# A change to a kernel

A Trainium2 kernel in raw Bass. Each change is traced through the code before it is run; then its result is given, and at the end why.

## The inputs

From the reference program:

~~~python
kernel_name = 'mk_xattn_ffn_d4_seqx_r8_f832e8'
~~~

The reference program's inputs, by name, type and shape:

~~~text
x: float32 [8, 256, 128]
ctx_768: float32 [8, 512, 96]
L0_xattn_Wq: float32 [128, 128]
L0_xattn_bq: float32 [128]
L0_xattn_Wk: float32 [96, 128]
L0_xattn_bk: float32 [128]
L0_xattn_Wv: float32 [96, 128]
L0_xattn_bv: float32 [128]
L0_xattn_Wo: float32 [128, 128]
L0_xattn_bo: float32 [128]
L0_xattn_ln_gamma: float32 [128]
L0_xattn_ln_beta: float32 [128]
L0_ffn_ln_g: float32 [128]
L0_ffn_ln_b: float32 [128]
L0_ffn_rW: float32 [128, 8]
L0_ffn_rb: float32 [8]
L0_ffn_W1: float32 [8, 128, 256]
L0_ffn_b1: float32 [8, 256]
L0_ffn_W2: float32 [8, 256, 128]
L0_ffn_b2: float32 [8, 128]
L1_xattn_W_d2v: float32 [128, 96]
L1_xattn_b_d2v: float32 [128]
L1_xattn_W_img: float32 [128, 128]
L1_xattn_b_img: float32 [128]
L1_xattn_W_txt: float32 [128, 128]
L1_xattn_b_txt: float32 [128]
L1_xattn_W_att0: float32 [64, 128]
L1_xattn_b_att0: float32 [64]
L1_xattn_W_att1: float32 [64, 128]
L1_xattn_b_att1: float32 [64]
L1_xattn_W_f1: float32 [512, 256]
L1_xattn_b_f1: float32 [512]
L1_xattn_W_f2: float32 [128, 512]
L1_xattn_b_f2: float32 [128]
L1_ffn_ln_g: float32 [128]
L1_ffn_ln_b: float32 [128]
L1_ffn_attn_w: float32 [128, 128]
L1_ffn_attn_b: float32 [128]
L1_ffn_gate_w: float32 [128, 8]
L1_ffn_w1: float32 [8, 128, 512]
L1_ffn_b1: float32 [8, 512]
L1_ffn_w2: float32 [8, 512, 128]
L1_ffn_b2: float32 [8, 128]
L1_ffn_next_w: float32 [128, 128]
L1_ffn_next_b: float32 [128]
L2_xattn_Wq: float32 [128, 512]
L2_xattn_Wk: float32 [96, 512]
L2_xattn_Wv: float32 [96, 512]
L2_xattn_Wo: float32 [512, 128]
L2_xattn_bo: float32 [128]
L2_ffn_W_Q: float32 [128, 128]
L2_ffn_W_K: float32 [128, 128]
L2_ffn_W_O: float32 [128, 128]
L2_ffn_W_inv: float32 [128, 128]
L2_ffn_V_fwd: float32 [8, 128, 64]
L2_ffn_W_fwd: float32 [8, 128, 64]
L2_ffn_U_fwd: float32 [8, 128, 64]
L2_ffn_b_fwd: float32 [8, 128]
L2_ffn_V_inv: float32 [8, 128, 64]
L2_ffn_W_inv_exp: float32 [8, 128, 64]
L2_ffn_U_inv: float32 [8, 128, 64]
L2_ffn_b_inv: float32 [8, 128]
L2_ffn_router_w1: float32 [128, 128]
L2_ffn_router_b1: float32 [128]
L2_ffn_router_w2: float32 [8, 128]
L2_ffn_router_b2: float32 [8]
L2_ffn_alpha_bi: float32 []
L2_ffn_expert_bias: float32 [8]
L3_xattn_Wq: float32 [128, 1024]
L3_xattn_Wk: float32 [96, 1024]
L3_xattn_Wv: float32 [96, 1024]
L3_xattn_Wo: float32 [1024, 128]
L3_xattn_bo: float32 [128]
L3_ffn_Wr: float32 [128, 8]
L3_ffn_br: float32 [8]
L3_ffn_W1: float32 [8, 128, 128]
L3_ffn_b1: float32 [8, 128]
L3_ffn_W2: float32 [8, 128, 128]
L3_ffn_b2: float32 [8, 128]
~~~

## The kernel

This version passes the check below. Parts that the changes do not touch are left out, as marked.

~~~python
from collections import namedtuple
from contextlib import ExitStack
import concourse.bass as bass
import numpy as np
from concourse import mybir
F32 = mybir.dt.float32
F32R = mybir.dt.float32r
BF16 = mybir.dt.bfloat16
I32 = mybir.dt.int32
ALU = mybir.AluOpType
ACT = mybir.ActivationFunctionType
AX = mybir.AxisListType
P = 128
B, T, D = 8, 256, 128
S, DC = 512, 96
N = B * T
TILES = N // P
TPB = T // P
KT = S // P
EPS = 1e-5
# ... lines 21 to 26 left out
C_SEL = C_INVN + TPB
# ... lines 28 to 42 left out
    def __init__(self, engine, sem, per_turn=0):
        self.engine, self.sem, self.per_turn = engine, sem, per_turn
# ... lines 45 to 67 left out
    def sems(self, names):
        return namedtuple("Semaphores", names)(*[self.sem(n) for n in names])
# ... lines 70 to 82 left out
    for first, end in runs:
        e.sem_clear(range(first, end))
def wait(e, sem, count):
    if not isinstance(count, int) or count > 0:
        e.wait_ge(sem, count)
def keep_busy(e, g, out, times):
    for _ in range(times):
        e.matmul(out[:, 0:P], g.ident, g.ident, start=True, stop=True)
# ... lines 91 to 100 left out
        self.g, self.tiles, self.twice = g, tiles, twice
# ... lines 102 to 104 left out
        self.stats = s.sb("ln_stats", [P, tiles, 6])
        self.mv = s.sb("ln_mean_var", [P, tiles, 2])
        self.held = s.sb("ln_held", [P, 1])
        self.var = s.sb("ln_var_eps", [P, tiles])
# ... lines 109 to 112 left out
        self.var_ready = s.sem("var_ready")
        self.rstd_ready = s.sem("rstd_ready")
# ... lines 115 to 137 left out
    def gpsimd(self, e, b):
        for n in range(self.norms):
            e.wait_ge(self.var_ready, self.norms * b + n + 1)
            e.tensor_tensor(self.rstd[:, :], self.var[:, :], self.g.neg_half[:, 0:self.tiles],
                            ALU.pow).then_inc(self.rstd_ready, 1)
    def tensor(self, e, b, out):
        e.wait_ge(self.z_ready, self.tiles * (b + 1))
        for i in range(self.tiles):
            last = e.transpose(out[:, i * P:(i + 1) * P], self.z[:, i, :], self.g.ident)
        last.then_inc(self.z_turned, 1)
class Ahead:
    def __init__(self, s, g, tiles, name="ahead", homes=None):
        self.g, self.tiles = g, tiles
        self.stats = s.sb(f"{name}_stats", [P, tiles, 6])
        self.mv = s.sb(f"{name}_mean_var", [P, tiles, 2])
        self.var = s.sb(f"{name}_var_eps", [P, tiles])
# ... lines 154 to 161 left out
        self.x_counted = s.sem(f"{name}_x_counted")
        self.neg_mean_ready = s.sem(f"{name}_neg_mean_ready")
        self.shift_ready = s.sem(f"{name}_shift_ready")
        self.var_ready = s.sem(f"{name}_var_ready")
        self.rstd_ready = s.sem(f"{name}_rstd_ready")
        self.z_ready = s.sem(f"{name}_z_ready")
        self.z_turned = s.sem(f"{name}_z_turned")
        self.z_kept = s.sem(f"{name}_z_kept")
        self.z_lo_ready = s.sem(f"{name}_z_lo_ready")
    def statistics(self, e, n, x, updated=None, count=0):
        if updated is not None:
            e.wait_ge(updated, count)
            e.memset(self.held[:, :], 0.0)
        for i in range(self.tiles):
            e.bn_stats(self.stats[:, i, :], x[i]).then_inc(self.x_counted, 1)
        e.wait_ge(self.x_counted, 2 * self.tiles * n + self.tiles)
        e.memset(self.held[:, :], 0.0)
        for i in range(self.tiles):
            e.bn_aggr(self.mv[:, i, :], self.stats[:, i, :]).then_inc(self.x_counted, 1)
        e.wait_ge(self.x_counted, 2 * self.tiles * n + 2 * self.tiles)
        e.tensor_scalar(self.var[:, :], self.mv[:, :, 1], EPS, None, ALU.add).then_inc(self.var_ready, 1)
    def gpsimd(self, e, n):
        e.wait_ge(self.var_ready, n + 1)
        e.tensor_tensor(self.rstd[:, :], self.var[:, :], self.g.neg_half[:, 0:self.tiles], ALU.pow).then_inc(self.rstd_ready, 1)
    def apply(self, e, n, x):
        e.wait_ge(self.rstd_ready, n + 1)
        for i in range(self.tiles):
            e.tensor_scalar(self.z[i], x[i], self.mv[:, i, 0:1], self.rstd[:, i:i + 1], ALU.subtract,
                            ALU.mult).then_inc(self.z_ready, 1)
    def negate_mean(self, e, n):
        e.tensor_scalar(self.neg_mean[:, :], self.mv[:, :, 0], -1.0, None, ALU.mult).then_inc(self.neg_mean_ready, 1)
    def shifts(self, e, n):
        e.wait_ge(self.neg_mean_ready, n + 1)
        e.wait_ge(self.rstd_ready, n + 1)
        e.tensor_tensor(self.shift[:, :], self.neg_mean[:, :], self.rstd[:, :], ALU.mult).then_inc(self.shift_ready, 1)
    def apply_scalar(self, e, n, x, tiles=None):
        e.wait_ge(self.shift_ready, n + 1)
        for i in tiles or range(self.tiles):
            e.activation(self.z[i], x[i], ACT.Identity, scale=self.rstd[:, i:i + 1],
                         bias=self.shift[:, i:i + 1]).then_inc(self.z_ready, 1)
    def tensor(self, e, n, out):
        e.wait_ge(self.z_ready, self.tiles * (n + 1))
        for i in range(self.tiles):
            last = e.transpose(out[:, i * P:(i + 1) * P], self.z[i], self.g.ident)
        last.then_inc(self.z_turned, 1)
# ... lines 207 to 237 left out
def l0_attention(nc, g, a):
    HEADS, HD = 16, 8
    GROUPS, GH = 4, 4
    STEPS = GROUPS * KT
    STACK = 4 * D
    with ExitStack() as ctx:
        s = Scope(nc, ctx, "l0a")
        front = Front(s, g)
        PARTS = 4
# ... lines 247 to 286 left out
        oT = s.sb("oT", [P, T])
        y, stats, mv, yvar, yrstd = g.l0_y.y, g.l0_y.stats, g.l0_y.mv, g.l0_y.var, g.l0_y.rstd
# ... lines 289 to 343 left out
        def _(e):
# ... lines 345 to 395 left out
            def update(b):
                per_batch = lambda ap: bcast(ap.unsqueeze(1), [P, TPB, D])
                xs = g.x[:, bass.ds(TPB * b, TPB), :]
                e.wait_ge(m.y_ready, TPB * b + TPB)
                e.tensor_tensor(y[:, :, :], y[:, :, :], per_batch(g.l0_gamma[:, :]), ALU.mult).then_inc(m.x_updated, 1)
                e.wait_ge(m.x_updated, 3 * b + 1)
                e.tensor_tensor(y[:, :, :], y[:, :, :], per_batch(g.l0_beta[:, :]), ALU.add).then_inc(m.x_updated, 1)
                e.wait_ge(m.x_updated, 3 * b + 2)
                e.tensor_tensor(xs, xs, y[:, :, :], ALU.add).then_inc(m.x_updated, 1)
# ... lines 405 to 419 left out
            def turn(b):
                before, after, after_that = parts(b)
# ... lines 422 to 468 left out
        def _(e):
            last_item = [None, None]
            def bank(n, kind, b, i=0):
                before = last_item[n % 2]
# ... lines 473 to 596 left out
            def between(b, n):
                before, after, after_that = parts(b)
# ... lines 599 to 622 left out
            def turn(b):
                before, after, _ = parts(b)
# ... lines 625 to 676 left out
        def _(e):
# ... lines 678 to 716 left out
            def turn(b):
                before, after, _ = parts(b)
# ... lines 719 to 746 left out
        def _(e):
# ... lines 748 to 886 left out
            def turn(b):
                before, after, after_that = parts(b)
# ... lines 889 to 978 left out
        self.stats = s.sb("y_stats", [P, TPB, 6])
        self.mv = s.sb("y_mean_var", [P, TPB, 2])
        self.var = s.sb("y_var", [P, TPB])
        self.rstd = s.sb("y_rstd", [P, TPB])
class FirstChunk:
    TILES = 4
    def __init__(self, s):
        CT = self.TILES
        self.w1_hi, self.w1_lo = s.sb("w1_hi", [P, E, 256], F32R), s.sb("w1_lo", [P, E, 256], F32R)
        self.stats = s.sb("stats", [P, CT, 6])
        self.mv = s.sb("mean_var", [P, CT, 2])
        self.var = s.sb("var_eps", [P, 2 * CT])
# ... lines 991 to 1013 left out
def l0_ffn(nc, g, a):
    HF = 256
    FT = HF // P
    CT = 4
# ... lines 1018 to 1033 left out
    with ExitStack() as ctx:
        s = Scope(nc, ctx, "l0f")
        first = g.l0_first
# ... lines 1037 to 1039 left out
        stats, mv, var, rstd, neg_mean = first.stats, first.mv, first.var, first.rstd, first.neg_mean
# ... lines 1041 to 1095 left out
        def _(e):
# ... lines 1097 to 1120 left out
            def end_attention():
                last = g.l0_y
                per_batch = lambda ap: bcast(ap.unsqueeze(1), [P, TPB, D])
                xs = g.x[:, TILES - TPB:TILES, :]
# ... lines 1125 to 1333 left out
        def _(e):
# ... lines 1335 to 1364 left out
            def base(c):
                wait(e, m.base_ready, 2 * c)
                wait(e, m.z_ready, CT * c)
                for t in range(CT):
                    xs = g.x[:, CT * c + t, :]
# ... lines 1370 to 1469 left out
        def _(e):
# ... lines 1471 to 1493 left out
            def statistics(c):
                if c == CHUNKS - 1:
                    e.wait_ge(m.last_updated, 3)
                for t in range(CT):
                    steps.add(e.bn_stats(stats[:, t, :], g.x[:, CT * c + t, :]))
                steps.settle()
                wait(e, m.z_ready, CT * (c - 1))
                for t in range(CT):
                    steps.add(e.bn_aggr(mv[:, t, :], stats[:, t, :]))
                steps.settle()
                wait(e, m.rstd_ready, c - 1)
                e.tensor_scalar(var[:, 0:CT], mv[:, :, 1], 1.0 + EPS, EPS * EPS, ALU.mult, ALU.add).then_inc(m.var_ready, 1)
                e.tensor_scalar(var[:, CT:2 * CT], mv[:, :, 1], EPS, None, ALU.add).then_inc(m.var_ready, 1)
                wait(e, m.base_ready, 2 * (c - 1))
                e.tensor_scalar(neg_mean[:, :], mv[:, :, 0], -1.0, None, ALU.mult).then_inc(m.neg_mean_ready, 1)
            def apply(c):
                e.wait_ge(m.rstd_ready, c)
                if c > 1:
                    e.wait_ge(m.aux_filled, aux_filled(c - 1, "z"))
                for t in range(CT):
                    e.tensor_scalar(z[:, t, :], g.x[:, CT * c + t, :], mv[:, t, 0:1], rstd[:, t:t + 1], ALU.subtract,
                                    ALU.mult).then_inc(m.z_ready, 1)
# ... lines 1516 to 1558 left out
            def finish(c):
                e.wait_ge(m.y_added, CT * E * (c + 1))
                e.wait_ge(m.x_based, CT * (c + 1))
                xs = g.x[:, CT * c:CT * (c + 1), :]
                e.tensor_tensor(xs, xs, acc[c % 2][:, :, :], ALU.add).then_inc(m.x_updated, 1)
            def add_last_to_x():
# ... lines 1565 to 1567 left out
                xs = g.x[:, CT * c:CT * (c + 1), :]
# ... lines 1569 to 1571 left out
                for t in range(CT):
                    xs = g.x[:, CT * c + t, :]
# ... lines 1574 to 1588 left out
            def scale_out(i, step, n):
                at = QW.index(n)
# ... lines 1591 to 1824 left out
class LastExperts:
    K = 2
    EARLY = B - 1
    def __init__(self, s, g, a):
        K = self.K
# ... lines 1830 to 1842 left out
    def w2(self, b, k):
        at = (b % 2 * self.K + k) * D
# ... lines 1845 to 1847 left out
    def load(self, sp, b):
        choice, at = (self.early, b) if b < self.EARLY else (self.final, 0)
        first, second = self.a["L3_ffn_W1"], self.a["L3_ffn_W2"]
        sp.wait_ge(choice.index_ready, 1)
        xs = [sp.value_load(choice.index_of(at, k), min_val=0, max_val=E - 1) for k in range(self.K)]
# ... lines 1853 to 1903 left out
    def gpsimd_bias(self, e, b):
        e.wait_ge(self.m.b2_kept, 1 if b < 4 else 2 if b < self.EARLY else 3)
        xs = self.x_of(b)
        e.tensor_tensor(xs, xs, bcast(self.b2[:, b, :].unsqueeze(1), [P, TPB, D]), ALU.add).then_inc(self.m.xe_biased, 1)
    def vector_update(self, e, b, src):
        e.wait_ge(self.m.xe_biased, b + 1)
        e.wait_ge(self.m.oe_ready, b + 1)
        xs = self.x_of(b)
        e.scalar_tensor_tensor(out=xs, in0=src[:, 0:T].rearrange("p (i d) -> p i d", d=D), scalar=1.0 / self.K, in1=xs,
                               op0=ALU.mult, op1=ALU.add).then_inc(self.m.xe_updated, 1)
def wide_attention(nc, g, name, HEADS, wq, wk, wv, wo, bo, last_tiles, last_tokens, a=None):
    HD = 64
    SCALE = HD ** -0.5
    C = HEADS // 2
    UNITS = 4
    AHEAD = 2
    (wq_hi, wq_lo), (wk_hi, wk_lo), (wv_hi, wv_lo) = wq, wk, wv
    z_hi, z_lo = g.z_hi, g.z_lo
    with ExitStack() as scope:
# ... lines 1923 to 1937 left out
        oT = g.arena[:, 2 * UNITS * S:2 * UNITS * S + C * T].rearrange("p (c t) -> p c t", t=T)
        ahead = Ahead(s, g, TPB)
# ... lines 1940 to 1965 left out
        def tiles_of(b):
            return [g.x[:, bass.ds(TPB * b + i, 1), :].squeeze(1) for i in range(TPB)]
# ... lines 1968 to 1986 left out
        def _(e):
# ... lines 1988 to 1997 left out
            def turn(b, side, more):
                xs = g.x[:, bass.ds(TPB * b, TPB), :]
# ... lines 2000 to 2035 left out
        def _(e):
            def project_q(b, c, side):
                n = C * b + c
                pair, tokens = slice(c * P, (c + 1) * P), bass.ds(b * T, T)
                wait(e, m.q_lo_ready, n)
                e.matmul(tps[0][:, 0:T], wq_hi[:, pair], z_hi[:, tokens], start=True, stop=False)
                e.matmul(tps[0][:, 0:T], wq_lo[:, pair], z_hi[:, tokens], start=False, stop=False)
                e.matmul(tps[0][:, 0:T], wq_hi[:, pair], z_lo[:, tokens], start=False, stop=True).then_inc(m.q_projected, 1)
            def project_k(b, c, side):
                n = C * b + c
                pair = slice(c * P, (c + 1) * P)
                wait(e, m.k_lo_ready, n)
                if c == 0:
                    e.wait_ge(m.c_lo_ready, b + 1)
                e.matmul(tps[1][:, :], wk_hi[:, pair], c_hi[side % SIDES][:, :], start=True, stop=False)
                e.matmul(tps[1][:, :], wk_lo[:, pair], c_hi[side % SIDES][:, :], start=False, stop=False)
                e.matmul(tps[1][:, :], wk_hi[:, pair], c_lo[side % SIDES][:, :], start=False, stop=True).then_inc(m.k_projected, 1)
            def project_v(b, c, side, out=None):
                out = work[1] if out is None else out
                half = slice(c // KT * 512, (c // KT + 1) * 512)
# ... lines 2056 to 2060 left out
                e.matmul(out[:, :], c_lo[side % SIDES][:, keys], wv_hi[:, half], start=False, stop=True).then_inc(m.v_projected, 1)
# ... lines 2062 to 2097 left out
            def weighted(b, c, side):
# ... lines 2099 to 2107 left out
                last.then_inc(m.o_ready, 1)
# ... lines 2109 to 2114 left out
            def join(b, i, out, pairs):
                e.wait_ge(m.o_kept, C * b + pairs.stop)
                for c in pairs:
                    last = e.matmul(out, oT[:, c, i * P:(i + 1) * P], wo[:, c, :], start=c == 0, stop=c == C - 1)
                return last
            def join_last(i, pairs):
                if i == 0 and pairs.start == 0:
                    e.wait_ge(m.q_lo_ready, C * B)
                    e.wait_ge(ahead.z_kept, B - 1)
# ... lines 2124 to 2129 left out
            def keep_warm(count):
                for i in range(count):
                    e.matmul(work[0][:, :], wq_hi[:, 0:P], z_hi[:, 0:512], start=True, stop=True)
            def turn(b, side, more):
                first = is_first(b)
                for c in range(C):
                    n = C * b + c
                    onward = c + AHEAD < C or more
                    on = (b, c + AHEAD, side) if c + AHEAD < C else (b + 1, c + AHEAD - C, 1 - side)
# ... lines 2139 to 2141 left out
                    if c == 0 and first:
                        scores(b, c)
                        project_q(0, 1, 0)
                        project_k(0, 1, 0)
# ... lines 2146 to 2148 left out
                    if c == 1 and first:
# ... lines 2150 to 2154 left out
                        project_q(0, 2, 0)
                        project_k(0, 2, 0)
                        for u in range(UNITS):
                            turned_in_cycle(b, c, turn_c, more, u)
                        project_q(0, 3, 0)
# ... lines 2160 to 2163 left out
                    if c == 2 and first:
                        e.wait_ge(m.v_kept, 4)
                        project_k(0, 3, 0)
                    if c == 2 and not first:
                        e.wait_ge(m.q_lo_ready, n + 2 if c + 1 < C or more else C * B)
                        for i in range(TPB):
                            last = join(b - 1, i, tps[0][:, i * P:(i + 1) * P], range(C))
                        last.then_inc(m.y_ready, 1)
                    weighted(*back)
                    if c == 3:
                        if onward:
                            turn_finished(b - 1, n - 1)
                        else:
                            e.wait_ge(m.q_lo_ready, C * B)
                            ahead.tensor(e, b - 1, tps[0])
                    if choosing and c == 4:
                        e.wait_ge(m.q_lo_ready, n + 2)
                        experts.early.tensor_scores(e, tps[0], g.zT[:, 0:(B - 1) * T:T])
                    if onward:
                        project_v(*on)
                        if choosing and c == 4:
# ... lines 2185 to 2195 stand in the diff
                    turned_in_cycle(b, c, turn_c, more, 0)
                    turned_in_cycle(b, c, turn_c, more, 1)
                    if choosing and c == 6:
                        e.wait_ge(m.k_lo_ready, C * B)
                        experts.early.tensor_turn(e, tps[1])
                    if closing and not experts:
                        join_last(0, range(0, C - 3))
                    if closing:
                        join_last(1, range(0, C - 3))
                    turned_in_cycle(b, c, turn_c, more, 2)
                    turned_in_cycle(b, c, turn_c, more, 3)
                    if c == 3 and first:
                        e.wait_ge(late.z_lo_ready, 1)
                        project_q(*on)
            project_q(0, 0, 0)
            keep_warm(2)
            project_k(0, 0, 0)
# ... lines 2213 to 2241 left out
            join_last(1, range(C - 1, C)).then_inc(m.y_ready, 1)
            if experts:
# ... lines 2244 to 2246 left out
                ahead.tensor(e, B - 1, bank(0))
                experts.tensor_hidden(e, 3, hidden_bank(3))
                e.wait_ge(ahead.z_kept, B)
# ... lines 2250 to 2265 left out
        def _(e):
            def keep_q(b, c):
# ... lines 2268 to 2270 left out
                e.activation(q_hi[c % 2][:, :], tps[0][:, 0:T], ACT.Copy, scale=SCALE).then_inc(m.q_hi_ready, 1)
            def keep_k(b, c):
# ... lines 2273 to 2275 left out
                e.activation(k_hi[c % 2][:, :], tps[1][:, :], ACT.Copy).then_inc(m.k_hi_ready, 1)
            def keep_v(b, c, side, src=work[1]):
                e.wait_ge(m.v_projected, C * b + c + 1)
                e.activation(values_of(side)[:, c % KT, c // KT * 512:(c // KT + 1) * 512], src[:, :], ACT.Copy).then_inc(m.v_kept, 1)
            def exps(b, c, u):
                n, at = C * b + c, slot(c, u)
# ... lines 2282 to 2284 left out
                e.activation(prob[at][:, :], scores_bank(b, c, u), ACT.Exp, bias=nmax[:, at:at + 1],
                             accum_out=rsum[:, at:at + 1]).then_inc(m.exp_ready, 1)
            def keep_turned(b, c, u, src):
                n = C * b + c
                e.wait_ge(m.turned, UNITS * n + u + 1)
                wait(e, m.o_ready, n - 1)
                e.activation(pT[c % 2][:, :, u % 2, u // 2 * P:u // 2 * P + P],
                             src[:, :].rearrange("p (t q) -> p t q", q=P), ACT.Copy).then_inc(m.pT_kept_act, 1)
            def keep_z(b, src):
                ahead.keep(e, b, g.zT[:, bass.ds(b * T, T)], src[:, 0:T])
            def turn(b, side, more):
                first = is_first(b)
                for c in range(C):
                    onward = c + AHEAD < C or more
                    on = (b, c + AHEAD, side) if c + AHEAD < C else (b + 1, c + AHEAD - C, 1 - side)
# ... lines 2300 to 2364 left out
        def _(e):
# ... lines 2366 to 2372 left out
            def maxima(b, c, i):
                at = slot(c, 2 * i)
# ... lines 2375 to 2378 left out
            def invert(b, c, i):
                at = slot(c, 2 * i)
# ... lines 2381 to 2391 left out
            def ahead_statistics(b):
                ahead.statistics(e, b, tiles_of(b), m.x_updated, TPB * (b + 1))
            def update(b, ys):
                e.wait_ge(m.x_biased, b + 1)
                e.wait_ge(m.y_ready, b + 1)
                for i in range(TPB):
                    xs = g.x[:, bass.ds(TPB * b + i, 1), :].squeeze(1)
                    e.tensor_tensor(xs, ys[i], xs, ALU.add).then_inc(m.x_updated, 1)
            def turn(b, side, more):
                first = is_first(b)
                for c in range(C):
                    onward = c + AHEAD < C or more
                    on = (b, c + AHEAD) if c + AHEAD < C else (b + 1, c + AHEAD - C)
# ... lines 2405 to 2500 left out
def l1_ffn(nc, g, a):
    FF = 512
    FT = FF // P
    MB = TILES // E
    PAIR = 2
    NT = PAIR * MB
    TURNS = E // PAIR
    W = MB * P
    HT = 4
    HID = 5
    HB = PAIR * FT // 2
# ... lines 2512 to 2514 left out
    with ExitStack() as ctx:
# ... lines 2516 to 2522 left out
        stats = s.sb("stats", [P, NT, 6])
        mv = s.sb("mean_var", [P, NT, 2])
        var = s.sb("var_eps", [P, 2 * NT])
# ... lines 2526 to 2537 left out
        ahead = Ahead(s, g, NT)
# ... lines 2539 to 2541 left out
        ops = s.ps("o")
# ... lines 2543 to 2692 left out
        def _(e):
# ... lines 2694 to 2705 left out
            def gelus(u, j):
                for f in range(FT):
                    n = j * FT + f
                    at = HB * u + n // 2
# ... lines 2710 to 2739 left out
        def _(e):
# ... lines 2741 to 2753 left out
            def statistics(u):
                e.wait_ge(m.x_fed, MB * (u + 1))
                for i, x in enumerate(expert_tiles(u)):
                    e.bn_stats(stats[:, i, :], x).then_inc(m.x_counted, 1)
                e.wait_ge(m.x_counted, 2 * NT * u + NT)
                for i in range(NT):
                    e.bn_aggr(mv[:, i, :], stats[:, i, :]).then_inc(m.x_counted, 1)
                e.wait_ge(m.x_counted, 2 * NT * (u + 1))
                wait(e, m.rstd_ready, 2 * u)
                e.tensor_scalar(var[:, NT:2 * NT], mv[:, :, 1], 1.0 + EPS, EPS * EPS, ALU.mult, ALU.add).then_inc(m.var_ready, 1)
                e.tensor_scalar(var[:, 0:NT], mv[:, :, 1], EPS, None, ALU.add).then_inc(m.var_ready, 1)
            def apply(u):
                x = expert_tiles(u)
                e.wait_ge(m.rstd_ready, 2 * u + 1)
                wait(e, m.z_turned, u - 1)
                for i in range(NT):
                    e.tensor_scalar(z[u % 2][:, i, :], x[i], mv[:, i, 0:1], rstd[:, NT + i:NT + i + 1], ALU.subtract,
                                    ALU.mult).then_inc(m.z_ready, 1)
                e.wait_ge(m.rstd_ready, 2 * u + 2)
                wait(e, m.xa_ready, u - 1)
                for i in range(NT):
                    e.tensor_scalar(inner[u % 2][:, i, :], x[i], mv[:, i, 0:1], rstd[:, i:i + 1], ALU.subtract,
                                    ALU.mult).then_inc(m.inner_ready, 1)
# ... lines 2777 to 2786 left out
            def update(u):
                e.wait_ge(m.og_ready, u + 1)
                for j in range(PAIR):
                    xs = x_e[:, PAIR * u + j, :, :]
                    e.tensor_tensor(xs, xs, og[:, j * MB:(j + 1) * MB, :], ALU.add).then_inc(m.x_updated, 1)
# ... lines 2792 to 2839 left out
def l2_ffn(nc, g, a):
    C = 4
    CT = 4
    W = CT * P
    TURNS = TILES // CT
    ROWS = 64
    with ExitStack() as outer:
# ... lines 2847 to 2849 left out
        wT = so.sb("wT", [P, N], F32R)
# ... lines 2851 to 2855 left out
        b_parts = so.sb("b_parts", [P, D], F32R)
        u_hi = g.split["2q"]
        u_lo = [g.z_lo[:, (2 + r) * W:(3 + r) * W] for r in range(2)]
        with ExitStack() as ctx:
# ... lines 2860 to 2864 left out
            PARTS = [(0, TILES - CT), (TILES - CT, TILES)]
# ... lines 2866 to 2929 left out
            def _(e):
# ... lines 2931 to 2942 left out
                def logits(c, r):
                    e.wait_ge(m.h_kept, 2 * c + r + 1)
                    part = c // (TURNS - 1)
                    for i in range(CT):
                        at = (r * TILES + CT * c + i) * E
# ... lines 2948 to 2950 left out
                for step in range(1, TURNS + 3):
# ... lines 2952 to 2961 left out
                    if 0 <= c < TURNS:
                        at = slice(c * W, (c + 1) * W)
# ... lines 2964 to 2974 left out
                e.wait_ge(late.z_kept, 1)
# ... lines 2976 to 2986 left out
            def _(e):
                for step in range(1, TURNS + 2):
# ... lines 2989 to 2991 left out
                    if 0 <= c < TURNS:
                        e.wait_ge(m.q_ready, c + 1)
                        e.activation(qT[0][:, c * W:(c + 1) * W], ring[place[c, "q"]][:, :], ACT.Copy).then_inc(m.q_kept, 1)
                    c = step - 2
                    if 0 <= c < TURNS:
                        e.wait_ge(m.iq_ready, c + 1)
                        e.activation(qT[1][:, c * W:(c + 1) * W], ring[place[c, "iq"]][:, :], ACT.Copy).then_inc(m.iq_kept, 1)
# ... lines 2999 to 3004 left out
                for n, (lo, hi) in enumerate(PARTS):
                    e.wait_ge(m.shifted_ready, n + 1)
                    e.activation(ex[:, :, lo:hi, :], shifted[:, :, lo:hi, :], ACT.Exp).then_inc(m.ex_ready, 1)
# ... lines 3008 to 3011 left out
            def _(e):
# ... lines 3013 to 3025 left out
                for step in range(1, TURNS + 2):
                    c = step - 1
                    if 0 <= c < TURNS:
                        e.wait_ge(m.k_ready, c + 1)
                        for n in range(CT // TPB):
                            e.tensor_tensor_scan(cum[0][:, c * W + n * T:c * W + (n + 1) * T], ones[:, :],
# ... lines 3032 to 3034 left out
                    if 0 <= c < TURNS:
                        e.wait_ge(m.ic_ready, c + 1)
                        e.tensor_copy(cum[1][:, c * W:(c + 1) * W], ring[place[c, "ic"]][:, :]).then_inc(m.ic_kept, 1)
                e.tensor_copy(sel[:, :], g.const[:, C_SEL:C_SEL + 2 * C * P]).then_inc(m.b_ready, 1)
                e.tensor_copy(b_parts[0:ROWS, :], g.l2_b[:, :]).then_inc(m.b_ready, 1)
                e.tensor_copy(b_parts[ROWS:P, :], zero[ROWS:P, :]).then_inc(m.b_ready, 1)
                e.wait_ge(m.b_ready, 3)
                low = slice(ROWS // 2, ROWS)
                e.tensor_tensor(b_parts[low, :], g.l2_b[low, :], b_parts[low, :], ALU.subtract).then_inc(m.b_ready, 1)
# ... lines 3044 to 3046 left out
                def shift(n):
                    lo, hi = PARTS[n]
                    e.wait_ge(m.logits_ready, 2 * (hi // CT))
                    then(e.tensor_tensor(biased[:, :, lo:hi, :],
                                         lps[n][:, 0:2 * TILES * E].rearrange("p (r i e) -> p r i e", r=2, e=E)[:, :, lo:hi, :],
                                         bcast(bias[:, :].unsqueeze(1).unsqueeze(1), shape(n)), ALU.add))
                    then(e.tensor_reduce(red[0][:, :, lo:hi], biased[:, :, lo:hi, :], AX.X, ALU.max))
                    e.tensor_tensor(shifted[:, :, lo:hi, :], biased[:, :, lo:hi, :],
                                    bcast(red[0][:, :, lo:hi].unsqueeze(3), shape(n)), ALU.subtract).then_inc(m.shifted_ready, 1)
                def total(n):
                    lo, hi = PARTS[n]
                    e.wait_ge(m.ex_ready, n + 1)
                    then(e.tensor_reduce(red[1][:, :, lo:hi], ex[:, :, lo:hi, :], AX.X, ALU.add))
                    then(e.reciprocal(red[2][:, :, lo:hi], red[1][:, :, lo:hi]))
                def place_weights(n):
                    lo, hi = PARTS[n]
                    then(e.tensor_tensor(red[3][:, :, lo:hi], red[2][:, :, lo:hi], scale[:, :, lo:hi], ALU.mult))
                    then(e.tensor_tensor(w[:, :, lo:hi, :], ex[:, :, lo:hi, :], bcast(red[3][:, :, lo:hi].unsqueeze(3), shape(n)), ALU.mult))
                    twice = [bcast(w[:, r, lo:hi, :].unsqueeze(2), [P, hi - lo, 2, E]) for r in range(2)]
                    for r in range(2):
                        e.tensor_copy(places_of[:, lo:hi, :, r, 0, :], twice[r]).then_inc(m.w_st_ready, 1)
                    for r in range(2):
                        e.wait_ge(m.w_st_ready, 4 * n + r + 1)
                        e.tensor_tensor(places_of[:, lo:hi, :, r, 1, :], twice[r], places_of[:, lo:hi, :, r, 0, :],
                                        ALU.subtract).then_inc(m.w_st_ready, 1)
# ... lines 3072 to 3081 left out
                e.wait_ge(m.b_ready, 4)
        with ExitStack() as ctx:
            s = Scope(nc, ctx, "l2f_experts")
            q_hi = [s.sb(f"q_hi{r}", [P, W], F32R) for r in range(2)]
            q_lo = [s.sb(f"q_lo{r}", [P, W], F32R) for r in range(2)]
            c_hi = [s.sb(f"c_hi{r}", [P, W], F32R) for r in range(2)]
            c_lo = [s.sb(f"c_lo{r}", [P, W], F32R) for r in range(2)]
            xv = [g.zT[:, i * W:(i + 1) * W] for i in range(2)]
            xy = [g.zT[:, (2 + i) * W:(3 + i) * W] for i in range(2)]
            prod = [s.sb(f"prod{i}", [P, W]) for i in range(2)]
            prod_hi = [s.sb("prod_hi", [P, W], F32R)[:, :], g.z_hi[:, 3 * W:4 * W]]
            prod_lo = [s.sb(f"prod_lo{i}", [P, W], F32R) for i in range(2)]
            oT = s.sb("oT", [P, W])
            xps = [s.ps(f"xv{i}") for i in range(2)]
            yps = [s.ps(f"yw{i}") for i in range(2)]
# ... lines 3097 to 3104 stand in the diff
            def tiles_of(u):
                return [g.x[:, bass.ds(CT * u + i, 1), :].squeeze(1) for i in range(CT)]
            def tokens_of(z, u):
                return z[:, bass.ds(u * W, W)]
            @block.gpsimd
            def _(e):
                def low_part(u, r, low, full, high):
                    e.wait_ge(m.hi_ready, 4 * u + 2 * r + 2)
                    e.tensor_tensor(low[r][:, :], full[r][:, u * W:(u + 1) * W], high[r][:, :], ALU.subtract).then_inc(m.lo_ready, 1)
                def product_low(k):
# ... lines 3115 to 3120 stand in the diff
                            low_part(u, 1, q_lo, qT, q_hi)
                        if n == 2:
# ... lines 3123 to 3134 stand in the diff
            @block.tensor
            def _(e):
                def products(u, n):
                    r, c = divmod(n, C)
                    if u == 0 and n == 0:
                        e.wait_ge(m.hi_ready, 1)
                    elif c == 0:
                        e.wait_ge(m.lo_ready, 4 * u + 2 * r - 1)
                    pair = slice(c * P, (c + 1) * P)
                    wait(e, m.xv_kept, STEPS * u + n - 1)
                    for k, (x, y) in enumerate(((v_hi, q_hi), (v_lo, q_hi), (v_hi, q_lo))):
                        if u == 0 and n == 0 and k == 2:
                            e.wait_ge(m.first_lo_ready, 1)
                        last = e.matmul(xps[n % 2][:, :], x[r][:, pair], y[r][:, :], start=k == 0, stop=k == 2)
                    last.then_inc(m.xv_ready, 1)
                    wait(e, m.xy_kept, STEPS * u + n - 1)
                    if u == 0 and n == 0:
                        e.wait_ge(m.first_lo_ready, 2)
                    elif c == 0:
                        e.wait_ge(m.lo_ready, 4 * u + 2 * r)
                    for k, (x, y) in enumerate(((w_hi, c_hi), (w_lo, c_hi), (w_hi, c_lo))):
                        last = e.matmul(yps[n % 2][:, :], x[r][:, pair], y[r][:, :], start=k == 0, stop=k == 2)
                    last.then_inc(m.yw_ready, 1)
                    wait(e, m.prod_ready, STEPS * u + n - 1)
                    e.matmul(wps[n % 2][:, :], sel[:, r * C * P + c * P:r * C * P + (c + 1) * P], wT[:, u * W:(u + 1) * W],
                             start=True, stop=True).then_inc(m.wb_ready, 1)
                def out(u, n):
# ... lines 3162 to 3194 stand in the diff
                    wait(e, m.yw_ready, STEPS * (u - 1) + 4 * r + 4)
                    e.activation(q_hi[r][:, :], qT[r][:, bass.ds(u * W, W)], ACT.Copy).then_inc(m.hi_ready, 1)
                    e.activation(c_hi[r][:, :], cum[r][:, bass.ds(u * W, W)], ACT.Copy).then_inc(m.hi_ready, 1)
                def keep_xv(u, n):
                    e.wait_ge(m.xv_ready, STEPS * u + n + 1)
# ... lines 3200 to 3207 stand in the diff
                        keep_xv(u, n)
                        if k:
                            product_high(k - 1)
                        if n == 0:
# ... lines 3212 to 3223 stand in the diff
                    e.wait_ge(m.prod_ready, k + 1)
                    wait(e, m.prod_used, k - 1)
                    e.activation(prod_hi[k % 2], prod[k % 2][:, :], ACT.Copy).then_inc(m.prod_hi_ready, 1)
# ... lines 3227 to 3232 stand in the diff
            def _(e):
                def multiply(u, n):
                    e.wait_ge(m.xv_kept, STEPS * u + n + 1)
                    e.wait_ge(m.yw_ready, STEPS * u + n + 1)
                    e.tensor_tensor(xy[n % 2][:, :], xv[n % 2][:, :], yps[n % 2][:, :], ALU.mult).then_inc(m.xy_kept, 1)
                    e.wait_ge(m.wb_ready, STEPS * u + n + 1)
# ... lines 3239 to 3269 stand in the diff
    INV_SQRT = 1.0 / np.sqrt(D)
    with ExitStack() as outer:
        so = Scope(nc, outer, "l1a")
        l1 = g.l1
        q, wscale, step, inverse, top = l1.q, l1.wscale, l1.step, l1.inverse, l1.top
        CTX, VIS, IMG, Z, FUSED, HID = range(6)
        img, avg, zT = l1.img, l1.avg, l1.zT
        hid = l1.big[:, :].rearrange("p (f n) -> p f n", f=FT)
        def w(n):
            return wscale[:, QW.index(n):QW.index(n) + 1]
        with ExitStack() as ctx:
            s = Scope(nc, ctx, "l1a_att")
            R = 2
            STEPS = R * B
            ORDER = [(0, 0), (1, 0), (2, 0), (0, 1)]
# ... lines 3285 to 3287 left out
            AT = {which: n for n, which in enumerate(ORDER)}
# ... lines 3289 to 3305 left out
            kT_ps, kr_ps, f_ps, ops = s.ps("kT"), s.ps("k_rows"), s.ps("f"), s.ps("o")
            sps = [s.ps(f"scores{i}") for i in range(TPB)]
            tps = [s.ps(f"turned{i}") for i in range(TPB)]
            m = s.sems(["scales_ready", "first_shifted", "first_shifted_z", "i_shifted", "z_shifted", "quantised_i", "quantised_z", "kT_projected",
                        "kT_kept", "kr_projected", "kr_kept", "f_projected", "f0_ready", "scores_ready", "max_ready",
                        "exp_ready", "rinv_ready", "prob_ready", "turned", "pT_kept", "o_ready", "f_updated", "top_ready",
                        "avg_scaled", "end_divided", "table_loaded"])
            block = s.block()
            def column(n, k):
                c = TPB * (n % 4) + k
                return slice(c, c + 1)
            @block.vector
            def _(e):
                def quantise_i(b):
# ... lines 3320 to 3323 left out
                    e.tensor_scalar(qi[:, b * S:(b + 1) * S], shift_i[b % 2][:, :], MAGIC, None, ALU.subtract
                                    ).then_inc(m.quantised_i, 1)
                def quantise_z(u):
# ... lines 3327 to 3330 left out
                    e.tensor_scalar(qz[:, u * 2 * T:(u + 1) * 2 * T], shift_z[:, :], MAGIC, None, ALU.subtract
# ... lines 3332 to 3335 left out
                def keep_rows(n):
                    r = ORDER[n][1]
                    e.wait_ge(m.kr_projected, n + 1)
                    wait(e, m.o_ready, n - KEPT_ROWS + 1)
# ... lines 3340 to 3352 left out
                def update(n):
                    b, r = ORDER[n]
                    z = zT[:, b * T:(b + 1) * T]
                    e.wait_ge(m.o_ready, n + 1)
                    e.scalar_tensor_tensor(out=z, in0=ops[:, 0:T], scalar=0.1, in1=z, op0=ALU.mult, op1=ALU.add
                                           ).then_inc(m.f_updated, 1)
# ... lines 3359 to 3558 left out
        with ExitStack() as ctx:
# ... lines 3560 to 3577 left out
            def _(e):
                for u in range(TILES // 4):
                    e.wait_ge(m.quantised, CHUNKS)
                    xs = g.x[:, 4 * u:4 * u + 4, :]
# ... lines 3582 to 3673 left out
def build(nc, a, stages=None):
    with ExitStack() as ctx, ExitStack() as for_l3, ExitStack() as for_l2, ExitStack() as for_arena, ExitStack() as for_l0, ExitStack() as for_turning, ExitStack() as for_l1, ExitStack() as for_wide, ExitStack() as for_zT:
# ... lines 3676 to 3758 left out
        g.l2_woT = transposed("l2_woT", "L2_ffn_W_O")
# ... lines 3760 to 3778 left out
        for i, w in enumerate(("L2_ffn_b_fwd", "L2_ffn_b_inv")):
            for part in range(4):
                at = 32 * (part // 2) + 16 * i + 8 * (part % 2)
# ... lines 3782 to 3852 left out
~~~

## The check

Each version is built for the chip and then run in the instruction-level simulator with its race detector on. The run must end, and the outputs must be finite and agree with the reference within bounds. A version can fail by a data race, a semaphore race, a deadlock, NaN or inf, wrong values, a read of memory that it has not written, or a refusal by the build. The simulator fills memory that was never written with NaN and refuses most reads of bytes that still belong to an earlier tile.

## Change 1, to the kernel above

~~~diff
--- before.py
+++ after.py
@@ -2185,11 +2185,14 @@
                             e.wait_ge(experts.early.scores_taken, 1)
                         if c == 2 and not first:
                             e.wait_ge(m.x_updated, TPB * b)
-                        if c == 3 and not first:
-                            e.wait_ge(ahead.z_kept, b)
-                        if not (c == 3 and first):
+                        if c == 3:
+                            project_k(*on)
+                            if not first:
+                                e.wait_ge(ahead.z_kept, b)
+                                project_q(*on)
+                        else:
                             project_q(*on)
-                        project_k(*on)
+                            project_k(*on)
                     closing = c == C - 1 and not more
                     if closing and experts:
                         join_last(0, range(0, C - 3))
@@ -3097,8 +3100,8 @@
             wps = [s.ps(f"weights{i}") for i in range(2)]
             ops = s.ps("out")
             ups = s.ps("update")
-            m = s.sems(["hi_ready", "lo_ready", "xv_ready", "xv_kept", "yw_ready", "xy_kept", "wb_ready", "prod_ready",
-                        "prod_hi_ready", "prod_lo_ready", "first_lo_ready", "prod_used", "o_ready", "oT_kept", "y_ready", "x_updated"])
+            m = s.sems(["last_lo_ready", "hi_ready", "lo_ready", "xv_ready", "xv_kept", "yw_ready", "xy_kept", "wb_ready", "prod_ready",
+                        "prod_hi_ready", "prod_lo_ready", "first_lo_ready", "prod_used", "oT_kept", "y_ready", "x_updated"])
             STEPS = 2 * C
             ahead = Ahead(s, g, CT, homes=[w[:, :] for w in (g.l1_attn_w, g.l1_next_w, g.l1_next_b, g.l1_bf2)])
             block = s.block()
@@ -3115,6 +3118,12 @@
                     e.wait_ge(m.prod_hi_ready, k + 1)
                     wait(e, m.prod_used, k - 1)
                     e.tensor_tensor(prod_lo[k % 2][:, :], prod[k % 2][:, :], prod_hi[k % 2], ALU.subtract).then_inc(m.prod_lo_ready, 1)
+                def norm_scales(u):
+                    e.wait_ge(ahead.x_counted, 2 * CT * (u + 1))
+                    e.tensor_scalar(ahead.var[:, :], ahead.mv[:, :, 1], EPS, None, ALU.add).then_inc(ahead.var_ready, 1)
+                    ahead.negate_mean(e, u)
+                    ahead.gpsimd(e, u)
+                    ahead.shifts(e, u)
                 for u in range(TURNS):
                     for n in range(STEPS):
                         if n == 0:
@@ -3123,12 +3132,12 @@
                             low_part(u, 1, c_lo, cum, c_hi)
                         if n == 4 and u + 1 < TURNS:
                             low_part(u + 1, 0, q_lo, qT, q_hi)
-                        if n == 5 and u > 0:
-                            ahead.gpsimd(e, u - 1)
-                            ahead.shifts(e, u - 1)
-                        if n == 7 and u + 1 < TURNS:
+                        if n == 5 and u + 1 < TURNS:
                             low_part(u + 1, 0, c_lo, cum, c_hi)
-                        product_low(STEPS * u + n)
+                        if n == 6 and u > 0:
+                            norm_scales(u - 1)
+                        if STEPS * u + n < STEPS * TURNS - 1:
+                            product_low(STEPS * u + n)
             def turns(e, turn):
                 for u in range(TURNS):
                     turn(u, u > 0, u + 1 < TURNS)
@@ -3162,33 +3171,54 @@
                     r, c = divmod(n, C)
                     if n == 0:
                         wait(e, m.oT_kept, u)
-                    e.wait_ge(m.prod_lo_ready, STEPS * u + n + 1)
                     at = slice(c * P, (c + 1) * P)
-                    e.matmul(ops[:, :], u_hi[r][:, at], prod_hi[n % 2], start=n == 0, stop=False)
+                    if n == 0:
+                        e.matmul(ops[:, :], b_parts[:, :], wT[:, u * W:(u + 1) * W], start=True, stop=False)
+                    e.wait_ge(m.prod_hi_ready, STEPS * u + n + 1)
+                    e.matmul(ops[:, :], u_hi[r][:, at], prod_hi[n % 2], start=False, stop=False)
                     e.matmul(ops[:, :], u_lo[r][:, at], prod_hi[n % 2], start=False, stop=False)
-                    e.matmul(ops[:, :], u_hi[r][:, at], prod_lo[n % 2][:, :], start=False, stop=False).then_inc(m.prod_used, 1)
-                    if n == STEPS - 1:
-                        e.matmul(ops[:, :], b_parts[:, :], wT[:, u * W:(u + 1) * W], start=False, stop=True).then_inc(m.o_ready, 1)
+                    if u == TURNS - 1 and n == STEPS - 1:
+                        ahead.tensor(e, TURNS - 2, ups)
+                        keep_busy(e, g, xps[0], 2)
+                    if u == TURNS - 1 and n == STEPS - 1:
+                        e.wait_ge(m.last_lo_ready, 1)
+                    else:
+                        e.wait_ge(m.prod_lo_ready, STEPS * u + n + 1)
+                    last = e.matmul(ops[:, :], u_hi[r][:, at], prod_lo[n % 2][:, :], start=False, stop=n == STEPS - 1)
+                    last.then_inc(m.prod_used, 1)
                 def output(u):
-                    e.wait_ge(m.oT_kept, u + 1)
-                    wait(e, ahead.z_lo_ready, u)
+                    if u == TURNS - 1:
+                        e.wait_ge(ahead.z_lo_ready, u)
+                    elif u > 1:
+                        e.wait_ge(ahead.z_lo_ready, u - 1)
+                    elif u:
+                        e.wait_ge(m.x_updated, u)
                     for i in range(CT):
+                        if u < TURNS - 1 and i == 0:
+                            e.wait_ge(m.oT_kept, u + 1)
+                        if u == TURNS - 1 and i % 2 == 0:
+                            e.wait_ge(m.oT_kept, u + 1 + i // 2)
                         last = e.matmul(ups[:, i * P:(i + 1) * P], oT[:, i * P:(i + 1) * P], g.l2_woT[:, :], start=True, stop=True)
+                        if u == TURNS - 1 and i == 1:
+                            last.then_inc(m.y_ready, 1)
                     last.then_inc(m.y_ready, 1)
                 def turn(u, before, after):
                     for n in range(STEPS):
                         products(u, n)
                         if n >= 2 or before:
                             out(u + (n - 2) // STEPS, (n - 2) % STEPS)
-                        if n == 3 and before:
+                        if n == 2 and before:
                             output(u - 1)
-                        if n == 1 and u > 1:
+                        if n == 5 and u > 1:
+                            e.wait_ge(m.x_updated, u)
                             ahead.tensor(e, u - 2, ups)
                 turns(e, turn)
-                ahead.tensor(e, TURNS - 2, ups)
                 out(TURNS - 1, STEPS - 2)
+                e.wait_ge(m.xv_kept, STEPS * TURNS - 1)
                 out(TURNS - 1, STEPS - 1)
+                keep_busy(e, g, xps[0], 3)
                 output(TURNS - 1)
+                keep_busy(e, g, xps[0], 4)
             @block.scalar
             def _(e):
                 def split(u, r):
@@ -3200,8 +3230,15 @@
                     wait(e, m.xy_kept, STEPS * u + n - 1)
                     e.activation(xv[n % 2][:, :], xps[n % 2][:, :], ACT.Copy).then_inc(m.xv_kept, 1)
                 def keep_o(u):
-                    e.wait_ge(m.o_ready, u + 1)
-                    e.activation(oT[:, :], ops[:, :], ACT.Copy).then_inc(m.oT_kept, 1)
+                    e.wait_ge(m.prod_used, STEPS * (u + 1))
+                    if u < TURNS - 1:
+                        e.activation(oT[:, :], ops[:, :], ACT.Copy).then_inc(m.oT_kept, 1)
+                    else:
+                        for half in (slice(0, W // 2), slice(W // 2, W)):
+                            e.activation(oT[:, half], ops[:, half], ACT.Copy).then_inc(m.oT_kept, 1)
+                def apply(u, tiles):
+                    e.wait_ge(ahead.rstd_ready, u + 1)
+                    ahead.apply_scalar(e, u, tiles_of(u), tiles)
                 def turn(u, before, after):
                     for n in range(STEPS):
                         k = STEPS * u + n
@@ -3212,12 +3249,14 @@
                             split(u, 1)
                         if n == 1 and before:
                             keep_o(u - 1)
+                        if n == 2 and u > 1:
+                            apply(u - 2, range(0, CT))
                         if n == 4 and after:
                             split(u + 1, 0)
-                        if n in (6, 7) and before:
-                            ahead.apply_scalar(e, u - 1, tiles_of(u - 1), range(2 * (n - 6), 2 * (n - 6) + 2))
-                        if n == 2 and u > 1:
+                        if n == 5 and u > 1:
                             keep_z(u - 2)
+                        if n == 7 and not after:
+                            apply(u - 1, range(0, 2))
                 def keep_z(u):
                     ahead.keep(e, u, tokens_of(g.z_hi, u), ups[:, :])
                 def product_high(k):
@@ -3227,6 +3266,7 @@
                 split(0, 0)
                 turns(e, turn)
                 product_high(STEPS * TURNS - 1)
+                apply(TURNS - 2, range(2, CT))
                 keep_z(TURNS - 2)
                 keep_o(TURNS - 1)
             @block.vector
@@ -3239,31 +3279,45 @@
                     e.wait_ge(m.xy_kept, STEPS * u + n + 1)
                     wait(e, m.prod_lo_ready, STEPS * u + n - 1)
                     e.tensor_tensor(prod[n % 2][:, :], xy[n % 2][:, :], wps[n % 2][:, :], ALU.mult).then_inc(m.prod_ready, 1)
-                def update(u):
-                    e.wait_ge(m.y_ready, u + 1)
-                    xs = g.x[:, bass.ds(CT * u, CT), :]
-                    e.tensor_tensor(xs, ups[:, :].rearrange("p (i d) -> p i d", d=D), xs, ALU.add).then_inc(m.x_updated, 1)
-                def ahead_statistics(u):
-                    ahead.statistics(e, u, tiles_of(u), m.x_updated, u + 1)
-                    ahead.negate_mean(e, u)
+                def update(u, lo=0, hi=CT, ys=0):
+                    e.wait_ge(m.y_ready, u + 1 + ys)
+                    xs = g.x[:, bass.ds(CT * u + lo, hi - lo), :]
+                    y = ups[:, lo * P:hi * P].rearrange("p (i d) -> p i d", d=D)
+                    e.tensor_tensor(xs, y, xs, ALU.add).then_inc(m.x_updated, 1)
+                def count(u):
+                    e.wait_ge(m.x_updated, u + 1)
+                    for i, x in enumerate(tiles_of(u)):
+                        e.bn_stats(ahead.stats[:, i, :], x).then_inc(ahead.x_counted, 1)
+                def aggregate(u):
+                    e.wait_ge(ahead.x_counted, 2 * CT * u + CT)
+                    for i in range(CT):
+                        e.bn_aggr(ahead.mv[:, i, :], ahead.stats[:, i, :]).then_inc(ahead.x_counted, 1)
+                def last_product_low(k):
+                    e.wait_ge(m.prod_hi_ready, k + 1)
+                    e.wait_ge(m.prod_used, k - 1)
+                    e.tensor_tensor(prod_lo[k % 2][:, :], prod[k % 2][:, :], prod_hi[k % 2], ALU.subtract).then_inc(m.last_lo_ready, 1)
                 def keep_z_low(u):
                     ahead.low(e, u, tokens_of(g.z_lo, u), ups[:, :], tokens_of(g.z_hi, u))
                 def turn(u, before, after):
                     for n in range(STEPS):
                         multiply(u, n)
+                        if n == 3 and before:
+                            update(u - 1)
                         if n == 4 and before:
-                            update(u - 1)
-                            ahead_statistics(u - 1)
-                        if n == 2 and u > 1:
+                            count(u - 1)
+                        if n == 5 and before:
+                            aggregate(u - 1)
+                        if n == 6 and u > 1:
                             keep_z_low(u - 2)
                 e.wait_ge(m.hi_ready, 1)
                 e.tensor_tensor(q_lo[0][:, :], qT[0][:, 0:W], q_hi[0][:, :], ALU.subtract).then_inc(m.first_lo_ready, 1)
                 e.wait_ge(m.hi_ready, 2)
                 e.tensor_tensor(c_lo[0][:, :], cum[0][:, 0:W], c_hi[0][:, :], ALU.subtract).then_inc(m.first_lo_ready, 1)
                 turns(e, turn)
-                e.wait_ge(m.prod_used, STEPS * (TURNS - 1) + C)
+                last_product_low(STEPS * TURNS - 1)
                 keep_z_low(TURNS - 2)
-                update(TURNS - 1)
+                update(TURNS - 1, 0, CT // 2)
+                update(TURNS - 1, CT // 2, CT, 1)
 QW = ["d2v", "img", "txt", "att0", "att1", "f1", "f2"]
 def l1_attention(nc, g, a):
     FT = 4
~~~

### Trace

1. Hunks in order.
- wide_attention, TensorE `turn`: at c == 3 `project_k` goes before the `z_kept` wait and `project_q` (banks `tps[1]`, `tps[0]`).
- l2_ffn semaphores: `last_lo_ready` added, `o_ready` removed.
- GpSimd: new `norm_scales` (writes `ahead.var`, `neg_mean`, `rstd`, `shift`) at n == 6; `low_part(u+1, 0, c_lo)` moves to n == 5; the last `product_low` is dropped.
- TensorE: the bias matmul opens the `ops` group; `output` moves to n == 2 with new waits; `ahead.tensor` into `ups` moves to n == 5; `keep_busy` on `xps[0]`; the last output is signalled in halves.
- ScalarE: `keep_o` waits on `prod_used`, last one in halves; `apply` and `keep_z` move.
- VectorE: `update` by halves, `count`, `aggregate`, `last_product_low`; the tail wait on `prod_used` is removed.

Numbers: TILES = 16, CT = 4, TURNS = 4, C = 4, STEPS = 8, W = 512, so k runs 0 to 31 and `ups` of 512 fp32 is one 2 KiB bank.

2. Hunk 1. For c == 3 and first, both versions issue `project_k` alone. Otherwise `project_k` now precedes `e.wait_ge(ahead.z_kept, b)`. It writes `tps[1]` behind its own `wait(e, m.k_lo_ready, n)`. The printed `ahead.tensor(e, b - 1, tps[0])` targets `tps[0]`, which `project_q` still writes behind the wait. The body of `turn_finished` is left out.

3. The `ops` group. `out(u, 0)` waits `oT_kept >= u`, then the bias matmul has `start=True` over all of `ops`; all later ones accumulate, the last at n == 7. `b_parts` is written in the earlier scope, whose vector block ends on `e.wait_ge(m.b_ready, 4)`. `keep_o(u)` waits `prod_used >= 8(u+1)`, raised by the group's final matmul. The Trainium skill, "TensorE: Matmul & The Clock Gate", states that matmuls start and end in program order, so the whole group is complete. `oT_kept` counts 1, 2, 3, then 4 and 5 for the halves, matching `u + 1 + i // 2` at u = 3.

4. Is `oT` overwritten while `output(u-1)` reads it? `keep_o(u)` needs `prod_used >= 8(u+1)`, from matmuls issued after `output(u-1)` (turn u, n == 2). Ordered by the same rule.

5. `prod`, `prod_hi`, `prod_lo`. `prod_lo_ready` now ends at 31. `out` needs at most 31 (k = 30); `multiply` needs at most k − 1 = 30. For k = 31 `last_product_low` waits `prod_hi_ready >= 32` and `prod_used >= 30`, and `out(3, 7)` waits `last_lo_ready`. The read of `prod_hi` moves behind `prod_hi_ready >= k+1`; its rewrite waits `prod_used >= k-1`, still the last reader. All counts are reachable.

6. Statistics chain. `aggregate(u)` writes `mv` in turn u+1, n == 5; `norm_scales(u)` waits `x_counted >= 8(u+1)`, which is 4 + 4 per round. Could `aggregate(u+1)` rewrite `mv` early? It follows multiplies of turn u+2 that wait `prod_lo_ready`, raised by `product_low` calls issued after `norm_scales(u)` and its semaphore waits on `var_ready` and `neg_mean_ready`. `apply(u)` (ScalarE, turn u+2, n == 2) reads `rstd` and `shift`; `norm_scales(u+1)` runs at n == 6, after `product_low(n = 5)`, which waits for a `product_high` queued later on ScalarE. The new operands are SBUF tiles, legal on GpSimd. `z_ready` reaches 12 through 4 + 4 + 2 + 2, as `ahead.tensor(e, 2, ups)` needs.

7. `ups` in the loop. Turn 1: `output(0)`, then `update(0)`. Turn 2: `output(1)` waits `x_updated >= 1`; `ahead.tensor(0)` at n == 5 waits `x_updated >= 2`. Turn 3: `output(2)` waits `z_lo_ready >= 1`; `ahead.tensor(1)` waits `x_updated >= 3`. In `out(3, 7)`, `ahead.tensor(2)` overwrites `ups` after `keep_z_low(1)` (VectorE, n == 6). `out(3, 7)` first waits `prod_hi_ready >= 32`, which follows `multiply(3, 7)`, queued after that read on VectorE. The bodies of `ahead.keep` and `ahead.low` are left out. The loop part holds.

8. Deadlock? `keep_z(u-2)` at ScalarE n == 5 waits for the transposes at TensorE n == 5. Before them TensorE needs `out(u, 3)`, hence `product_high(8u+3)`, issued at ScalarE n == 4. In the tail, `product_high(31)` and `apply(2, 2..3)` precede `keep_z(2)`, and `last_product_low` precedes `keep_z_low(2)`. No cycle appears.

9. `keep_busy` on `xps[0]`. The last read is `keep_xv(3, 6)`, k = 30, which brings `xv_kept` to 31. `e.wait_ge(m.xv_kept, STEPS * TURNS - 1)` = 31 stands before every call. That covers it.

10. The removed wait `prod_used >= 28`. `u_lo` lies in `g.z_lo` columns 1024 to 2047, and `keep_z_low(2)` writes columns 1024 to 1535, which is `u_lo[0]`, last read at k = 27. `last_product_low(31)` waits `prod_used >= 30` just before, a stronger condition. `keep_z_low(1)` writes columns 512 to 1023, outside `u_lo`.

11. Tail: `keep_o(3)` halves against TensorE. ScalarE reads `ops` after `prod_used >= 32`; TensorE then writes only `xps[0]` and `ups`. No shared bank there.

12. Tail: `output(3)` against `update(3, 0, 2)`.
- TensorE: waits `z_lo_ready >= 3`, `oT_kept >= 4`; matmuls i = 0, 1 write `ups[:, 0:256]`; `last.then_inc(m.y_ready, 1)` makes `y_ready` 4.
- TensorE: waits `oT_kept >= 5` only; matmuls i = 2, 3 write `ups[:, 256:512]`; `y_ready` becomes 5.
- VectorE: `update(TURNS - 1, 0, CT // 2)` waits `y_ready >= 4` and reads `ups[:, 0:256]` on all 128 partitions.

Does anything order that read against matmuls i = 2, 3? They wait on no `x_updated` count, and the read waits for 4, not 5. `oT_kept` = 5 comes from ScalarE, which does not wait for this VectorE read. The columns are disjoint, but bytes 0 to 1023 and 1024 to 2047 of each partition lie in one bank, as 512 fp32 columns fill exactly one. The Trainium skill, "PSUM — Partial Sum Buffer", states that two engines on one bank and quadrant collide even at disjoint columns, and that PSUM must be guarded by bank, not by address. The unchanged code raised `y_ready` once, after all four matmuls; the split removes that guard. The two accesses are unordered on every schedule.

13. Semaphore side of the split: `y_ready` has one incrementing engine with in-order completion, so 4 and 5 each mean one matmul. `x_updated` now ends at 5 instead of 4, with no printed wait above 3 in this block.

14. Weighing. Counts, slots and the accumulation group close on printed lines, and no cycle was found. The one open fault is step 12: a VectorE read of `ups` unordered against TensorE writes to the same bank, certain as a missing order. The run should reach the tail of l2_ffn and be stopped there for a PSUM bank conflict.

Verdict before the run: it fails with a data race (chance of passing: 27 in 100).

### Result

The version failed with a data race.

~~~text
PsumBankConflict: PSUM bank conflict (core 0): DVE READ(l2f_experts_update_ps) and the earlier PE WRITE(l2f_experts_update_ps) both use PSUM bank 7, partitions 0-31, and nothing orders them: the earlier instruction is PE instruction #4395 and engine DVE is only synchronized with PE instructions through #4393.
Prior Instruction I-10186 :  PE Matmult out=[dt.float32@l2f_experts_update_ps_set+384:[[512, 128], [1, 128]]] in=[dt.float32@w_l2_woT_set:[[128, 128], [1, 128]], dt.float32@l2f_experts_oT_set+384:[[512, 128], [1, 128]]] start_tensor_calc=True stop_tensor_calc=True tile_size=(128, 128) tile_position=(0, 0)  update:S[l2f_experts_y_ready]++1
Current Instruction I-10712 : DVE TensorTensor wait:S[l2f_experts_y_ready]>=4 out=[dt.float32@x_tokens_set+1536:[[2048, 128], [1, 256]]] in=[dt.float32@l2f_experts_update_ps_set:[[512, 128], [1, 256]], dt.float32@x_tokens_set+1536:[[2048, 128], [1, 256]]] op=AluOpType.add  update:S[l2f_experts_x_updated]++1
~~~

## Trying a fix

Step 12 found this. PE #4395 is matmul i = 3 (`+384`); `y_ready >= 4` covers only #4393, i = 1, while the DVE read uses bank 7. The halves need separate banks: `yps[0]`, idle after `multiply(3, 7)`, keeps the early update that waiting for 5 would lose.

~~~diff
--- before.py
+++ after.py
@@ -3199,5 +3199,6 @@
                         if u == TURNS - 1 and i % 2 == 0:
                             e.wait_ge(m.oT_kept, u + 1 + i // 2)
-                        last = e.matmul(ups[:, i * P:(i + 1) * P], oT[:, i * P:(i + 1) * P], g.l2_woT[:, :], start=True, stop=True)
+                        into = yps[0] if u == TURNS - 1 and i >= CT // 2 else ups
+                        last = e.matmul(into[:, i * P:(i + 1) * P], oT[:, i * P:(i + 1) * P], g.l2_woT[:, :], start=True, stop=True)
                         if u == TURNS - 1 and i == 1:
                             last.then_inc(m.y_ready, 1)
@@ -3283,5 +3284,6 @@
                     e.wait_ge(m.y_ready, u + 1 + ys)
                     xs = g.x[:, bass.ds(CT * u + lo, hi - lo), :]
-                    y = ups[:, lo * P:hi * P].rearrange("p (i d) -> p i d", d=D)
+                    src = yps[0] if lo else ups
+                    y = src[:, lo * P:hi * P].rearrange("p (i d) -> p i d", d=D)
                     e.tensor_tensor(xs, y, xs, ALU.add).then_inc(m.x_updated, 1)
                 def count(u):
~~~

Matmuls i = 2, 3 leave the bank of `ups`, so the read at `y_ready >= 4` meets no later PE write. TensorE passes `last_lo_ready`, raised after every `multiply`, before writing `yps[0]`, and the second update waits for 5. No count or allocation changes. The remaining risk is a fault in the tail after this read, or wrong values, which the early stop would have hidden. Chance of passing: 87 in 100.

The patched version passed the check.

The run confirms that nothing of the fault remains in the simulator; the patched version was not run on a chip. The patch cures the fault: matmuls `i` = 2, 3 and the second `update` use `yps[0]`, while the first still starts at `y_ready` = 4. It gives up no overlap and no part of the change, and adds no wait. No run tested the other hunks alone.

## Why change 1 failed

The rule comes from the Trainium skill, "PSUM — Partial Sum Buffer": two engines on one bank and quadrant collide even at disjoint columns. On a chip an overlap raises `PSUM_COLLISION`, and the reader mostly gets wrong data (not run). Before the change one increment of `y_ready` followed all four matmuls, so the read of `ups` came after every write.

The trace in hindsight. Step 12 decided it and holds. Steps 2 and 7 rested partly on left-out bodies (`turn_finished`, `ahead.keep`, `ahead.low`). The patched version keeps those lines unchanged and passed, so the simulator finds no fault there; that settles nothing about the chip.

To carry over. When a change adds an early semaphore increment so that a reader can start on part of a PSUM tile, check whether the matmuls still to come write the same bank and quadrant. Disjoint columns of one bank do not keep two engines apart.
